# A change to a kernel

A Trainium2 kernel in raw Bass. Each change is traced through the code before it is run; then its result is given, and at the end why.

## The inputs

From the reference program:

~~~python
kernel_name = 'mk_conv_seq_d1_conv_nchw512_04e874'
_drawn_inputs = setup_inputs
def setup_inputs(seed: int = 0):
    np.random.seed(seed)
    _w = jnp.asarray
    def _rec_inputs():
        import jax
        import jax.numpy as jnp
        _gk = jax.random.key(seed)
        x = 7.22e-05 + 1 * jax.random.normal(jax.random.fold_in(_gk, 1), (16, 512, 32, 32), jnp.float32)
        return x
    x = _rec_inputs()
    def _L0_conv_setup():
        import jax, jax.numpy as jnp
        import numpy as np
        NUM_GROUPS = 32
        EPS = 1e-06
        def group_norm(x, gamma, beta):
            B, C, H, W = x.shape
            xg = x.reshape(B, NUM_GROUPS, C // NUM_GROUPS, H, W)
            mean = xg.mean(axis=(2, 3, 4), keepdims=True)
            var = xg.var(axis=(2, 3, 4), keepdims=True)
            xn = ((xg - mean) * jax.lax.rsqrt(var + EPS)).reshape(B, C, H, W)
            return xn * gamma[None, :, None, None] + beta[None, :, None, None]
        def conv1x1(x, w, b):
            return jnp.einsum('bchw,oc->bohw', x, w) + b[None, :, None, None]
        key = jax.random.key(seed)
        B, C, H, W = (16, 512, 32, 32)
        ks = jax.random.split(key, 12)
        s = 1.0 / np.sqrt(C)
        return {'x': jax.random.normal(ks[0], (B, C, H, W), dtype=jnp.float32), 'gn_gamma': jnp.ones((C,), dtype=jnp.float32), 'gn_beta': jnp.zeros((C,), dtype=jnp.float32), 'wq': jax.random.normal(ks[1], (C, C), dtype=jnp.float32) * s, 'bq': jnp.zeros((C,), dtype=jnp.float32), 'wk': jax.random.normal(ks[2], (C, C), dtype=jnp.float32) * s, 'bk': jnp.zeros((C,), dtype=jnp.float32), 'wv': jax.random.normal(ks[3], (C, C), dtype=jnp.float32) * s, 'bv': jnp.zeros((C,), dtype=jnp.float32), 'wp': jax.random.normal(ks[4], (C, C), dtype=jnp.float32) * s, 'bp': jnp.zeros((C,), dtype=jnp.float32)}
    _L0_conv_all = _L0_conv_setup()
    _L0_conv_in = {k: v for k, v in _L0_conv_all.items() if k in ('gn_gamma', 'gn_beta', 'wq', 'bq', 'wk', 'bk', 'wv', 'bv', 'wp', 'bp', )}
    del _L0_conv_all
    return {
        "x": x,
        "L0_conv_gn_gamma": _L0_conv_in["gn_gamma"],
        "L0_conv_gn_beta": _L0_conv_in["gn_beta"],
        "L0_conv_wq": _L0_conv_in["wq"],
        "L0_conv_bq": _L0_conv_in["bq"],
        "L0_conv_wk": _L0_conv_in["wk"],
        "L0_conv_bk": _L0_conv_in["bk"],
        "L0_conv_wv": _L0_conv_in["wv"],
        "L0_conv_bv": _L0_conv_in["bv"],
        "L0_conv_wp": _L0_conv_in["wp"],
        "L0_conv_bp": _L0_conv_in["bp"],
    }
def setup_inputs(seed=0):
    import zlib
    import numpy as np
    out = dict(_drawn_inputs(seed))
    spreads = {'L0_conv_gn_gamma': (1.0, 0.551),
     'L0_conv_gn_beta': (0.0, 0.1),
     'L0_conv_bq': (0.0, 0.8),
     'L0_conv_bk': (0.0, 0.8),
     'L0_conv_bv': (0.0, 0.1),
     'L0_conv_bp': (0.0, 0.1)}
    factors = {}
    for name, (base, spread) in spreads.items():
        noise = np.random.default_rng([zlib.crc32(name.encode()), seed]).standard_normal(out[name].shape)
        drawn = base * np.exp(spread * noise) if base else spread * noise
        out[name] = jnp.asarray(drawn.astype(out[name].dtype))
    for name, factor in factors.items():
        out[name] = (out[name] * factor).astype(out[name].dtype)
    return out
~~~

## The kernel

This version passes the check below. Parts that the changes do not touch are left out, as marked.

~~~python
from contextlib import ExitStack
import numpy as np
import concourse.bass as bass
from concourse import mybir
F32 = mybir.dt.float32
F32R = mybir.dt.float32r
ALU = mybir.AluOpType
# ... lines 8 to 14 stand in the diff
    NT = N // P
    HN = N // 2
    TH = NT // 2
    GROUP = C // 32
    EPS = 1e-6
    SCALE = float(C) ** -0.5
# ... lines 21 to 46 stand in the diff
    with ctx:
        def sb(name, shape, dt=F32):
            return ctx.enter_context(nc.sbuf_tensor(name, shape, dt))
        def sem(name):
            return ctx.enter_context(nc.semaphore(name))
        x_in = sb("x_in", [P, 2, N])
        xn_hi = [sb(f"xn_hi{p}", [P, KC, N], F32R) for p in range(2)]
# ... lines 54 to 70 stand in the diff
        u_bias = sb("u_bias", [P, KC])
        k_row = sb("k_row", [P, KC])
        o_bias = sb("o_bias", [P, KC])
# ... lines 74 to 77 left out
        t_bias = sb("t_bias", [P, 2, NT])
# ... lines 79 to 92 left out
        neg_shift = sb("neg_shift", [P, 2])
        row_sum = sb("row_sum", [P, 2])
        row_inv = sb("row_inv", [P, 2])
        with ExitStack() as early:
            w_q, w_k, w_v, w_pt = [early.enter_context(nc.sbuf_tensor(n, [P, KC, C], F32))
                                   for n in ("w_q", "w_k", "w_v", "w_pt")]
            x_0 = early.enter_context(nc.sbuf_tensor("x_0", [P, KC, N], F32))
            bias_dot = early.enter_context(nc.sbuf_tensor("bias_dot", [P, 3, C], F32))
        v_hi = sb("v_hi", [P, NT, C], F32R)
        v_lo = sb("v_lo", [P, NT, C], F32R)
# ... lines 103 to 122 stand in the diff
        s_uhi = sem("s_uhi")
        s_vhi = sem("s_vhi")
        s_exp = sem("s_exp")
        s_pthi = sem("s_pthi")
        s_free = sem("s_free")
        s_bias = sem("s_bias")
        s_bn = sem("s_bn")
        s_mv = sem("s_mv")
        s_mom1_hi = sem("s_mom1_hi")
        s_mom1 = sem("s_mom1")
# ... lines 133 to 136 left out
        s_mom2 = sem("s_mom2")
# ... lines 138 to 145 left out
        s_colout = sem("s_colout")
        s_max = sem("s_max")
# ... lines 148 to 153 stand in the diff
            return ap[bass.ds(b, 1), chunk * P:(chunk + 1) * P, n0:n0 + n].rearrange("a p i -> p (a i)")
        @block.sync
        def _(sp):
            def load_pair(b, pair):
                for j in range(2):
# ... lines 159 to 198 stand in the diff
            def step(instruction):
                instruction.then_inc(s_const, 1)
                done[0] += 1
# ... lines 202 to 213 stand in the diff
            pool.wait_ge(s_const, made)
            made = step(nc.gpsimd.affine_select(out=blocks, in_=blocks, compare_op=ALU.is_ge, fill=0.0, base=GROUP - 1,
                                                pattern=[[GROUP, P // GROUP], [0, GROUP]], channel_multiplier=-1))
# ... lines 217 to 219 left out
            for m in range(1 - NQ, NQ):
                made = step(nc.gpsimd.affine_select(out=diagonals, in_=diagonals, compare_op=ALU.not_equal, fill=1.0,
                                                    base=Q * m, pattern=[[-1, P]], channel_multiplier=1))
# ... lines 223 to 239 left out
        def _(pe):
            def product(acc, left_hi, left_lo, right_hi, right_lo, n, inc):
                for k in range(n):
                    nc.tensor.matmul(acc, left_hi(k), right_hi(k), start=(k == 0), stop=False)
                    nc.tensor.matmul(acc, left_hi(k), right_lo(k), start=False, stop=False)
# ... lines 245 to 282 stand in the diff
                            pix = slice(jh * HN, (jh + 1) * HN)
# ... lines 284 to 344 stand in the diff
                last.then_inc(s_acc, 1)
            pe.wait_ge(s_const, CONST_STEPS)
            pe.wait_ge(s_wq, 16)
            pe.wait_ge(s_wk, 16)
# ... lines 349 to 364 stand in the diff
                if j == 2:
# ... lines 366 to 372 stand in the diff
            body(B - 2, 0, True, False)
            body(B - 1, 1, False, False)
        @block.scalar
        def _(act):
            def split_x(b, p, chunk, src):
                act.wait_ge(s_y, KC * b + chunk + 1)
                nc.scalar.activation(xn_hi[p][:, chunk, :], src, ACT.Identity,
# ... lines 380 to 424 stand in the diff
            for g in range(KC):
                if g < 2:
# ... lines 427 to 430 left out
            for g in range(KC):
                split_u(g, *early_turn("U", g))
            for j in range(NT):
# ... lines 434 to 439 stand in the diff
            body(B - 2, 0, True, False)
            body(B - 1, 1, False, False)
        @block.vector
        def _(dve):
            def moments(src, k):
                for n in range(2):
                    last = nc.vector.bn_stats(bn[:, k, n * BN_OUT:(n + 1) * BN_OUT], src[:, n * HN:(n + 1) * HN])
                last.then_inc(s_bn, 1)
            def pair_moments(b, pair, j):
                dve.wait_ge(s_x[j], 16 * (set_of(b, pair)))
                moments(x_in[:, j, :], j)
            def aggregate(n):
                for k in range(n):
                    last = nc.vector.bn_aggr(mv[:, k, :], bn[:, k, :])
                last.then_inc(s_mv, 1)
            def split_moment(src, s, n, s_hi, s_lo):
                nc.vector.tensor_copy(mom[:, 0:n], src).then_inc(s_hi, 1)
                dve.wait_ge(s_hi, s + 1)
                nc.vector.tensor_tensor(mom[:, n:2 * n], src, mom[:, 0:n].bitcast(F32), ALU.subtract).then_inc(s_lo, 1)
            def split_mean(s, n):
                dve.wait_ge(s_mv, s + 1)
# ... lines 461 to 467 stand in the diff
                dve.wait_ge(s_free, at + 1)
                nc.vector.tensor_tensor(dev[:, 0:n], mv[:, 0:n, 0], mean[:, 0:n], ALU.subtract).then_inc(s_dev, 1)
                dve.wait_ge(s_dev, s + 1)
                nc.vector.tensor_tensor(sq[:, 0:n], dev[:, 0:n], dev[:, 0:n], ALU.mult).then_inc(s_sq, 1)
                dve.wait_ge(s_sq, s + 1)
                nc.vector.tensor_tensor(ex[:, 0:n], sq[:, 0:n], mv[:, 0:n, 1], ALU.add).then_inc(s_ex, 1)
                dve.wait_ge(s_ex, s + 1)
                split_moment(ex[:, 0:n], s, n, s_mom2_hi, s_mom2)
            def centre(s, n, k0, src):
                dve.wait_ge(s_rstd, s + 1)
                nc.vector.tensor_tensor(gain[:, 0:n], rstd[:, 0:n], vec[:, GAMMA, k0:k0 + n], ALU.mult).then_inc(s_gain, 1)
# ... lines 479 to 488 left out
            def add_kdot(b, chunk, src):
# ... lines 490 to 492 left out
                else:
                    dve.wait_ge(s_kdot, KC * b + chunk)
                    nc.vector.scalar_tensor_tensor(out=kdot[:], in0=src,
                                                   scalar=k_row[:, chunk:chunk + 1], in1=kdot[:], op0=ALU.mult,
                                                   op1=ALU.add).then_inc(s_kdot, 1)
            def partial_sums(n, src, width):
# ... lines 499 to 501 left out
                nc.vector.tensor_copy(col_hi[:, 0:width], kdot_q[:, 0:width]).then_inc(s_colhi, 1)
                dve.wait_ge(s_colhi, n + 1)
                nc.vector.tensor_tensor(col_lo[:, 0:width], kdot_q[:, 0:width], col_hi[:, 0:width].bitcast(F32),
                                        ALU.subtract).then_inc(s_collo, 1)
            def image_sums(b):
                dve.wait_ge(s_kdot, KC * b + KC)
                partial_sums(b + 2, kdot[:], N // Q)
            def read_columns(n, dst, width):
# ... lines 510 to 526 stand in the diff
                nc.vector.tensor_reduce(row_max[:, t % 2:t % 2 + 1], ps_e[:, t % 2, :], AX.X, ALU.max).then_inc(s_max, 1)
                dve.wait_ge(s_max, NT * b + t + 1)
                nc.vector.scalar_tensor_tensor(out=neg_shift[:, t % 2:t % 2 + 1], in0=row_max[:, t % 2:t % 2 + 1],
                                               scalar=t_bias[:, p, t:t + 1], in1=t_bias[:, p, t:t + 1], op0=ALU.add,
                                               op1=ALU.subtract, reverse1=True).then_inc(s_shift, 1)
            def normalise(b, t):
# ... lines 533 to 576 stand in the diff
                    centre(s, 2, 2 * pair, x_in)
                    split_x(bs, ps, 2 * pair, x_in[:, 0, :])
                for g in range(KC):
                    result(b, h, g, *at("O", h, g))
                    if stats and g == 0:
                        add_kdot(bs, 2 * pair, x_in[:, 0, :])
                        split_x(bs, ps, 2 * pair + 1, x_in[:, 1, :])
                    if stats and g == 1:
# ... lines 585 to 600 stand in the diff
                for k in range(KC):
                    if k == 0:
                        nc.vector.tensor_scalar(bias_dot[:, which, :], weight[:, 0, :], vec[:, column, 0:1], None,
                                                ALU.mult).then_inc(s_bdot, 1)
                    else:
                        dve.wait_ge(s_bdot, KC * which + k)
                        nc.vector.scalar_tensor_tensor(out=bias_dot[:, which, :], in0=weight[:, k, :],
                                                       scalar=vec[:, column, k:k + 1], in1=bias_dot[:, which, :],
                                                       op0=ALU.mult, op1=ALU.add).then_inc(s_bdot, 1)
# ... lines 610 to 637 left out
            dve.wait_ge(s_colout, 1)
            nc.vector.tensor_scalar(k_row[:], columns[:, 1, :], SCALE, None, ALU.mult).then_inc(s_bias, 1)
            nc.vector.tensor_scalar(u_bias[:], columns[:, 0, :], SCALE, None, ALU.mult).then_inc(s_bias, 1)
            nc.vector.tensor_tensor(k_tmp[:, 0, :], vec[:, BQ, :], vec[:, BK, :], ALU.mult).then_inc(s_bias, 1)
            dve.wait_ge(s_bias, 1)
            nc.vector.tensor_tensor(k_tmp[:, 1, :], k_row[:], vec[:, BETA, :], ALU.mult).then_inc(s_bias, 1)
            dve.wait_ge(s_bias, 4)
            nc.vector.tensor_reduce(k_sum[:], k_tmp[:], AX.X, ALU.add).then_inc(s_bias, 1)
            dve.wait_ge(s_bias, 5)
            nc.vector.scalar_tensor_tensor(out=k_const[:], in0=k_sum[:, 0:1], scalar=SCALE, in1=k_sum[:, 1:2],
                                           op0=ALU.mult, op1=ALU.add).then_inc(s_bias, 1)
            split_weight(m_hi, m_lo, 2, 1.0, KC + 2, *early_turn("M", 2))
# ... lines 650 to 661 stand in the diff
            aggregate(2)
            split_mean(1, 2)
            read_columns(1, columns[:, 0, :], KC)
            dve.wait_ge(s_colout, 2)
# ... lines 666 to 672 stand in the diff
                    spread(1, 2, *early_turn("S1", 1))
                if j == 4:
                    image_sums(0)
                if j == 5:
                    gathered(var, 2, *early_turn("S2", 1))
            centre(1, 2, 0, x_in)
            read_columns(2, t_bias[:, 0, :], NT)
# ... lines 680 to 685 stand in the diff
            body(B - 2, 0, True, False)
            body(B - 1, 1, False, False)
def kernel(**inputs):
# ... lines 689 to 694 left out
    arrays = {
# ... lines 696 to 698 left out
        "wv": np.ascontiguousarray(inputs["L0_conv_wv"]),
        "wp_t": np.ascontiguousarray(np.asarray(inputs["L0_conv_wp"]).T),
        "vecs": np.ascontiguousarray(np.stack(columns, axis=1)),
    }
# ... lines 703 to 708 stand in the diff
~~~

## The check

Each version is built for the chip and then run in the instruction-level simulator with its race detector on. The run must end, and the outputs must be finite and agree with the reference within bounds. A version can fail by a data race, a semaphore race, a deadlock, NaN or inf, wrong values, a read of memory that it has not written, or a refusal by the build. The simulator fills memory that was never written with NaN and refuses most reads of bytes that still belong to an earlier tile.

## Change 1, to the kernel above

~~~diff
--- before.py
+++ after.py
@@ -8,7 +8,7 @@
 ACT = mybir.ActivationFunctionType
 AX = mybir.AxisListType
 GAMMA, BETA, BQ, BK, BV, BP = range(6)
-def build(nc, x, wq, wk, wv, wpt, vecs, out):
+def build(nc, x, wq, wk, wv, wpt, vecs, scratch, out):
     B, C, N = x.shape
     P = 128
     KC = C // P
@@ -21,26 +21,27 @@
     BN_OUT = 6
     Q = 32
     NQ = P // Q
-    CONST_STEPS = 17
+    CONST_STEPS = 15
+    BANKS = 4
     def image_turns(has_next, has_next2):
-        return ([("S1", 0), ("S2", 0)] * has_next + [("U", 1, g) for g in range(KC)] + [("O", 0, g) for g in range(KC)]
-                + [("S1", 1), ("S2", 1)] * has_next2
-                + [("U", 0, g) for g in range(KC)] * has_next + [("O", 1, g) for g in range(KC)]
-                + [("V", j) for j in range(NT)] * has_next)
+        return ([("U", 1, 0), ("U", 1, 1)] + [("S1", 0)] * has_next + [("U", 1, 2), ("U", 1, 3)] + [("S2", 0)] * has_next
+                + [("O", 0, g) for g in range(KC)]
+                + [("U", 0, 0), ("U", 0, 1)] * has_next + [("S1", 1)] * has_next2 + [("U", 0, 2), ("U", 0, 3)] * has_next
+                + [("S2", 1)] * has_next2 + [("O", 1, g) for g in range(KC)] + [("V", j) for j in range(NT)] * has_next)
     TURNS = len(image_turns(True, True))
     FIRST = {what: n for n, what in enumerate(
         [("G", 0), ("G", 1), ("G", 2), ("S1", 0), ("G", 3), ("S2", 0)] + [("M", g) for g in range(KC)]
         + [("U", g) for g in range(KC)] + [("V", 0), ("V", 1), ("V", 2), ("S1", 1), ("V", 3), ("V", 4), ("V", 5),
                                            ("S2", 1), ("V", 6), ("V", 7)])}
-    assert TURNS % 2 == 0 and len(FIRST) % 2 == 0
+    assert TURNS % BANKS == 0 and len(FIRST) % BANKS == 0
     def turns(b, has_next=True, has_next2=True):
         start = len(FIRST) + TURNS * b
         if isinstance(b, int) and b == B - 1:
             start += len(image_turns(True, False)) - TURNS
         table = {what: n for n, what in enumerate(image_turns(has_next, has_next2))}
-        return lambda *what: (start + table[what], table[what] % 2)
+        return lambda *what: (start + table[what], table[what] % BANKS)
     def early_turn(*what):
-        return FIRST[what], FIRST[what] % 2
+        return FIRST[what], FIRST[what] % BANKS
     def set_of(b, pair):
         return 2 * b + pair - 1
     ctx = ExitStack()
@@ -54,17 +55,18 @@
         xn_lo = [sb(f"xn_lo{p}", [P, KC, N], F32R) for p in range(2)]
         u_hi = sb("u_hi", [P, KC, HN], F32R)
         u_lo = sb("u_lo", [P, KC, HN], F32R)
-        prob = sb("prob", [P, 2, N])
+        prob = sb("prob", [P, N])
+        blocks_out = sb("blocks_out", [P, NQ, NT, Q])
+        blocks_in = sb("blocks_in", [P, NQ, NT, Q])
         g_hi = sb("g_hi", [P, KC, C], F32R)
         g_lo = sb("g_lo", [P, KC, C], F32R)
         m_hi = sb("m_hi", [P, KC, C], F32R)
         m_lo = sb("m_lo", [P, KC, C], F32R)
-        res = sb("res", [P, KC, HN])
+        res = sb("res", [P, 2, HN])
         kdot = sb("kdot", [P, N])
         kdot_q = sb("kdot_q", [P, N // Q])
         col_hi = sb("col_hi", [P, N // Q], F32R)
         col_lo = sb("col_lo", [P, N // Q], F32R)
-        ident = sb("ident", [P, P])
         avg = sb("avg", [P, P], F32R)
         same = sb("same", [P, P], F32R)
         vec = sb("vec", [P, 6, KC])
@@ -103,20 +105,20 @@
         pt_hi = sb("pt_hi", [P, NT, HN], F32R)
         pt_lo = sb("pt_lo", [P, NT, HN], F32R)
         ps_e = ctx.enter_context(nc.psum_tensor("ps_e", [P, 2, N], F32))
-        ps_t = ctx.enter_context(nc.psum_tensor("ps_t", [P, N], F32))
-        ps_a = ctx.enter_context(nc.psum_tensor("ps_a", [P, 2, HN], F32))
+        ps_a = ctx.enter_context(nc.psum_tensor("ps_a", [P, BANKS, HN], F32))
         s_vec = sem("s_vec")
         s_wq, s_wk, s_wv, s_wpt = sem("s_wq"), sem("s_wk"), sem("s_wv"), sem("s_wpt")
         s_x0 = [sem(f"s_x0{k}") for k in range(KC)]
         s_x = [sem(f"s_x{j}") for j in range(2)]
-        s_res = [sem(f"s_res{g}") for g in range(KC)]
-        s_out = [sem(f"s_out{g}") for g in range(KC)]
+        s_res = [sem(f"s_res{g}") for g in range(2)]
+        s_out = [sem(f"s_out{g}") for g in range(2)]
+        s_spill = sem("s_spill")
+        s_fetch = sem("s_fetch")
         s_const = sem("s_const")
         s_var_eps = sem("s_var_eps")
         s_rstd = sem("s_rstd")
         s_acc = sem("s_acc")
         s_e = sem("s_e")
-        s_t = sem("s_t")
         s_col = sem("s_col")
         s_whi = sem("s_whi")
         s_xhi = sem("s_xhi")
@@ -148,6 +150,7 @@
         s_shift = sem("s_shift")
         s_inv = sem("s_inv")
         s_p = sem("s_p")
+        s_blocks = sem("s_blocks")
         s_ptlo = sem("s_ptlo")
         block = ctx.enter_context(nc.Block())
         def image_rows(ap, b, chunk, n0, n):
@@ -159,40 +162,69 @@
                     if not (isinstance(b, int) and b == 1 and pair == 0):
                         sp.wait_ge(s_kdot, KC * b + 2 * pair + j - 1)
                     sp.dma_start(x_in[:, j, :], image_rows(x, b, 2 * pair + j, 0, N)).then_inc(s_x[j], 16)
-            def load_residual(b, h):
+            def load_residual(b, h, g):
+                n = 2 * b + h
+                if not (isinstance(b, int) and b == 0 and h == 0 and g < 2):
+                    sp.wait_ge(s_out[g % 2], 16 * (2 * n + g // 2))
+                sp.dma_start(res[:, g % 2, :], image_rows(x, b, g, h * HN, HN)).then_inc(s_res[g % 2], 16)
+            def store(b, h, g, at):
+                sp.wait_ge(s_free, at("O", h, g)[0] + 1)
+                sp.dma_start(image_rows(out, b, g, h * HN, HN), res[:, g % 2, :]).then_inc(s_out[g % 2], 16)
+            def spill(b, t):
+                sp.wait_ge(s_blocks, NT * b + t + 1)
+                for q in range(NQ):
+                    sp.dma_start(scratch[t, :, :, q, :].rearrange("r b e -> b r e"),
+                                 blocks_out[q * Q:(q + 1) * Q, :, :, :].rearrange("b r t a -> b r (t a)")
+                                 ).then_inc(s_spill, 16)
+            def fetch(b, t):
+                tiles, spilled = NT * b + t, 16 * NQ * (NT * b + t + 1)
+                if not isinstance(b, int):
+                    tiles, spilled = nc.sync.snap(tiles), nc.sync.snap(spilled)
+                sp.wait_ge(s_spill, spilled)
+                if not (isinstance(b, int) and b == 0 and t == 0):
+                    sp.wait_ge(s_ptlo, tiles)
+                sp.dma_start(blocks_in[:].rearrange("p q t a -> p (q t a)"),
+                             scratch[t].rearrange("r b q e -> (r b) (q e)")).then_inc(s_fetch, 16)
+            def half(b, h, at, tiles, load):
+                for n, (bt, t) in enumerate(tiles):
+                    spill(bt, t)
+                    if n < 3:
+                        fetch(bt, t)
                 for g in range(KC):
-                    if not (isinstance(b, int) and b == 0 and h == 0):
-                        sp.wait_ge(s_out[g], 16 * (2 * b + h))
-                    sp.dma_start(res[:, g, :], image_rows(x, b, g, h * HN, HN)).then_inc(s_res[g], 16)
-            def store(b, h, at):
-                for g in range(KC):
-                    sp.wait_ge(s_free, at("O", h, g)[0] + 1)
-                    sp.dma_start(image_rows(out, b, g, h * HN, HN), res[:, g, :]).then_inc(s_out[g], 16)
+                    store(b, h, g, at)
+                    if g < 2:
+                        load_residual(b, h, g + 2)
+                if len(tiles) == 4:
+                    fetch(*tiles[3])
+                if load:
+                    load_pair(*load)
             def body(b, has_next, has_next2):
                 at = turns(b, has_next, has_next2)
-                store(b, 0, at)
-                if has_next2:
-                    load_pair(b + 2, 0)
-                load_residual(b, 1)
-                store(b, 1, at)
-                if has_next2:
-                    load_pair(b + 2, 1)
+                half(b, 0, at, [(b, 2), (b, 3), (b, 4), (b, 5)], (b + 2, 0) if has_next2 else None)
+                for g in range(2):
+                    load_residual(b, 1, g)
+                half(b, 1, at, [(b, 6), (b, 7)] + [(b + 1, 0), (b + 1, 1)] * has_next, (b + 2, 1) if has_next2 else None)
                 if has_next:
-                    load_residual(b + 1, 0)
+                    for g in range(2):
+                        load_residual(b + 1, 0, g)
             sp.dma_start(vec[:], vecs).then_inc(s_vec, 16)
             sp.dma_start(w_q[:], wq.rearrange("(k p) c -> p k c", p=P)).then_inc(s_wq, 16)
             for k in range(KC):
                 sp.dma_start(x_0[:, k, :], image_rows(x, 0, k, 0, N)).then_inc(s_x0[k], 16)
             load_pair(1, 0)
-            load_residual(0, 0)
+            for g in range(2):
+                load_residual(0, 0, g)
             load_pair(1, 1)
+            for t in range(2):
+                spill(0, t)
+                fetch(0, t)
             with nc.sync.Fori(0, B // 2 - 1) as i:
                 for p in range(2):
                     body(2 * i + p, True, True)
             body(B - 2, True, False)
             body(B - 1, False, False)
-            for g in range(KC):
-                sp.wait_ge(s_out[g], 16 * 2 * B)
+            for g in range(2):
+                sp.wait_ge(s_out[g], 16 * 4 * B)
         @block.gpsimd
         def _(pool):
             done = [0]
@@ -202,12 +234,9 @@
                 return done[0]
             step(nc.gpsimd.memset(eps[:], EPS))
             step(nc.gpsimd.memset(half_neg[:], -0.5))
-            step(nc.gpsimd.memset(ident[:], 0.0))
             step(nc.gpsimd.memset(kdot[:, 0:P], 1.0 / GROUP))
             made = step(nc.gpsimd.memset(kdot[:, P:2 * P], 0.0))
             pool.wait_ge(s_const, made)
-            step(nc.gpsimd.affine_select(out=ident[:], in_=ident[:], compare_op=ALU.not_equal, fill=1.0, base=0,
-                                         pattern=[[-1, P]], channel_multiplier=1))
             blocks = kdot[:, 0:P].rearrange("p (g c) -> p g c", c=GROUP)
             made = step(nc.gpsimd.affine_select(out=blocks, in_=blocks, compare_op=ALU.is_ge, fill=0.0, base=0,
                                                 pattern=[[-GROUP, P // GROUP], [0, GROUP]], channel_multiplier=1))
@@ -245,38 +274,44 @@
                     last = nc.tensor.matmul(acc, left_lo(k), right_hi(k), start=False, stop=(k == n - 1))
                 last.then_inc(inc, 1)
             def bank(index):
-                return ps_a[:, index % 2, :]
+                return ps_a[:, index, :]
             def u_turn(b, p, h, g, at, index):
                 pe.wait_ge(s_xlo, KC * b + KC)
-                pe.wait_ge(s_free, at - 1)
+                pe.wait_ge(s_free, at - BANKS + 1)
                 cols = slice(g * P, (g + 1) * P)
                 pix = slice(h * HN, (h + 1) * HN)
                 product(bank(index), lambda k: g_hi[:, k, cols], lambda k: g_lo[:, k, cols],
                         lambda k: xn_hi[p][:, k, pix], lambda k: xn_lo[p][:, k, pix], KC, s_acc)
             def v_turn(p, j, at, index):
-                pe.wait_ge(s_free, at - 1)
+                pe.wait_ge(s_free, at - BANKS + 1)
                 pix = slice(j * P, (j + 1) * P)
                 product(bank(index), lambda k: xn_hi[p][:, k, pix], lambda k: xn_lo[p][:, k, pix],
                         lambda k: m_hi[:, k, :], lambda k: m_lo[:, k, :], KC, s_acc)
             def o_turn(b, h, g, at, index):
                 pe.wait_ge(s_ptlo, NT * b + TH * h + TH)
-                pe.wait_ge(s_free, at - 1)
+                pe.wait_ge(s_free, at - BANKS + 1)
                 cols = slice(g * P, (g + 1) * P)
                 product(bank(index), lambda j: v_hi[:, j, cols], lambda j: v_lo[:, j, cols],
                         lambda j: pt_hi[:, j, :], lambda j: pt_lo[:, j, :], NT, s_acc)
             def column_sums(n, width):
                 pe.wait_ge(s_collo, n + 1)
-                if isinstance(n, int) and n:
-                    pe.wait_ge(s_colout, n)
-                nc.tensor.matmul(ps_t[:, 0:width], same[:], col_hi[:, 0:width], start=True, stop=False)
-                nc.tensor.matmul(ps_t[:, 0:width], same[:], col_lo[:, 0:width], start=False, stop=True).then_inc(s_col, 1)
+                out_ps = ps_e[:, 0, 0:width]
+                nc.tensor.matmul(out_ps, same[:], col_hi[:, 0:width], start=True, stop=False)
+                nc.tensor.matmul(out_ps, same[:], col_lo[:, 0:width], start=False, stop=True).then_inc(s_col, 1)
             def average(waited, s, n, at, index):
                 pe.wait_ge(waited, s + 1)
-                pe.wait_ge(s_free, at - 1)
+                if not isinstance(at, int) or at >= BANKS:
+                    pe.wait_ge(s_free, at - BANKS + 1)
                 nc.tensor.matmul(bank(index)[:, 0:2 * n], avg[:], mom[:, 0:2 * n], start=True, stop=True).then_inc(s_acc, 1)
-            def scores(b, p, t):
+            def scores(b, p, t, u_turns=None):
+                if t == 0:
+                    pe.wait_ge(s_colout, b + 3)
+                if not (isinstance(b, int) and b == 0 and t < 2):
+                    pe.wait_ge(s_exp, NT * b + t - 1)
                 tile = slice(t % TH * P, (t % TH + 1) * P)
                 for k in range(KC):
+                    if u_turns:
+                        pe.wait_ge(s_free, u_turns[k] + 1)
                     for left, right, start, stop in ((u_hi, xn_hi[p], k == 0, False), (u_hi, xn_lo[p], False, False),
                                                      (u_lo, xn_hi[p], False, k == KC - 1)):
                         for jh in range(2):
@@ -284,61 +319,42 @@
                             last = nc.tensor.matmul(ps_e[:, t % 2, pix], left[:, k, tile], right[:, k, pix],
                                                     start=start, stop=stop)
                 last.then_inc(s_e, 1)
-            def transposes(b, t):
-                pe.wait_ge(s_p, NT * b + t + 1)
-                if t % TH:
-                    pe.wait_ge(s_ptlo, NT * b + t)
-                for j in range(NT):
-                    cols = slice(j * P, (j + 1) * P)
-                    last = nc.tensor.transpose(ps_t[:, cols], prob[:, t % 2, cols], ident[:])
-                last.then_inc(s_t, 1)
             def body(b, p, has_next, has_next2):
                 at = turns(b, has_next, has_next2)
-                scores(b, p, 0)
-                scores(b, p, 1)
-                transposes(b, 0)
                 scores(b, p, 2)
-                transposes(b, 1)
-                if has_next:
-                    average(s_mom1, set_of(b + 1, 1), 2, *at("S1", 0))
                 scores(b, p, 3)
-                transposes(b, 2)
+                for g in range(KC):
+                    u_turn(b, p, 1, g, *at("U", 1, g))
+                    if has_next and g == 1:
+                        average(s_mom1, set_of(b + 1, 1), 2, *at("S1", 0))
+                scores(b, p, 4, [at("U", 1, g)[0] for g in range(KC)])
                 if has_next:
                     average(s_mom2, set_of(b + 1, 1), 2, *at("S2", 0))
-                for g in range(KC):
-                    u_turn(b, p, 1, g, *at("U", 1, g))
-                    if g == KC - 2:
-                        transposes(b, 3)
+                scores(b, p, 5)
                 for g in range(KC):
                     o_turn(b, 0, g, *at("O", 0, g))
-                scores(b, p, 4)
+                scores(b, p, 6)
+                scores(b, p, 7)
                 if has_next:
-                    column_sums(b + 3, N // Q)
-                scores(b, p, 5)
-                if has_next:
-                    pe.wait_ge(s_colout, b + 4)
-                transposes(b, 4)
-                scores(b, p, 6)
-                transposes(b, 5)
-                if has_next2:
-                    average(s_mom1, set_of(b + 2, 0), 2, *at("S1", 1))
-                scores(b, p, 7)
-                transposes(b, 6)
-                if has_next2:
-                    average(s_mom2, set_of(b + 2, 0), 2, *at("S2", 1))
-                for g in range(KC):
-                    if has_next:
+                    for g in range(KC):
                         u_turn(b + 1, 1 - p, 0, g, *at("U", 0, g))
-                    if g == KC - 2:
-                        transposes(b, 7)
+                        if has_next2 and g == 1:
+                            average(s_mom1, set_of(b + 2, 0), 2, *at("S1", 1))
+                        if g == 2:
+                            pe.wait_ge(s_exp, NT * b + NT - 1)
+                            column_sums(b + 3, N // Q)
+                    scores(b + 1, 1 - p, 0, [at("U", 0, g)[0] for g in range(KC)])
+                    if has_next2:
+                        average(s_mom2, set_of(b + 2, 0), 2, *at("S2", 1))
+                    scores(b + 1, 1 - p, 1)
                 for g in range(KC):
                     o_turn(b, 1, g, *at("O", 1, g))
                 if has_next:
                     for j in range(NT):
                         v_turn(1 - p, j, *at("V", j))
-            def weight_product(left, right, g, index):
-                if index >= 2:
-                    pe.wait_ge(s_free, index - 1)
+            def weight_product(left, right, g, at, index):
+                if at >= BANKS:
+                    pe.wait_ge(s_free, at - BANKS + 1)
                 for k in range(KC):
                     last = nc.tensor.matmul(bank(index), left[:, k, g * P:(g + 1) * P], right[:, k, :],
                                             start=(k == 0), stop=(k == KC - 1))
@@ -349,16 +365,17 @@
             for g in range(KC):
                 if g == 3:
                     average(s_mom1, 0, KC, *early_turn("S1", 0))
-                weight_product(w_q, w_k, g, FIRST[("G", g)])
+                weight_product(w_q, w_k, g, *early_turn("G", g))
             average(s_mom2, 0, KC, *early_turn("S2", 0))
             pe.wait_ge(s_wv, 16)
             pe.wait_ge(s_wpt, 16)
             for g in range(KC):
-                weight_product(w_v, w_pt, g, FIRST[("M", g)])
+                weight_product(w_v, w_pt, g, *early_turn("M", g))
                 if g == 1:
                     column_sums(0, 2 * C // Q)
             for g in range(KC):
                 u_turn(0, 0, 0, g, *early_turn("U", g))
+            pe.wait_ge(s_colout, 1)
             column_sums(1, C // Q)
             for j in range(NT):
                 v_turn(0, j, *early_turn("V", j))
@@ -366,7 +383,10 @@
                     average(s_mom1, 1, 2, *early_turn("S1", 1))
                 if j == 5:
                     average(s_mom2, 1, 2, *early_turn("S2", 1))
+            pe.wait_ge(s_colout, 2)
             column_sums(2, N // Q)
+            scores(0, 0, 0)
+            scores(0, 0, 1)
             with nc.tensor.Fori(0, B // 2 - 1) as i:
                 for p in range(2):
                     body(2 * i + p, p, True, True)
@@ -380,45 +400,55 @@
                                      bias=vec[:, BETA, chunk:chunk + 1]).then_inc(s_xhi, 1)
             def split_u(g, at, index):
                 act.wait_ge(s_acc, at + 1)
-                nc.scalar.activation(u_hi[:, g, :], ps_a[:, index % 2, :], ACT.Identity,
+                nc.scalar.activation(u_hi[:, g, :], ps_a[:, index, :], ACT.Identity,
                                      bias=u_bias[:, g:g + 1]).then_inc(s_uhi, 1)
             def split_v(j, at, index):
                 act.wait_ge(s_acc, at + 1)
-                nc.scalar.activation(v_hi[:, j, :], ps_a[:, index % 2, :], ACT.Copy).then_inc(s_vhi, 1)
+                nc.scalar.activation(v_hi[:, j, :], ps_a[:, index, :], ACT.Copy).then_inc(s_vhi, 1)
             def exponent(b, t):
                 act.wait_ge(s_shift, NT * b + t + 1)
-                nc.scalar.activation(prob[:, t % 2, :], ps_e[:, t % 2, :], ACT.Exp, bias=neg_shift[:, t % 2:t % 2 + 1],
+                nc.scalar.activation(prob[:], ps_e[:, t % 2, :], ACT.Exp, bias=neg_shift[:, t % 2:t % 2 + 1],
                                      accum_out=row_sum[:, t % 2:t % 2 + 1]).then_inc(s_exp, 1)
             def split_pt(b, t):
-                act.wait_ge(s_t, NT * b + t + 1)
+                act.wait_ge(s_fetch, 16 * (NT * b + t + 1))
                 cols = slice(t % TH * P, (t % TH + 1) * P)
-                nc.scalar.activation(pt_hi[:, :, cols], ps_t[:].rearrange("p (j i) -> p j i", i=P),
-                                     ACT.Copy).then_inc(s_pthi, 1)
-            def half(b, h, at, u_half, u_turns, chunks):
-                for t in range(TH * h, TH * h + TH):
-                    if t % TH:
-                        split_pt(b, t - 1)
-                    exponent(b, t)
+                nc.scalar.activation(pt_hi[:, :, cols].rearrange("p t (q a) -> p t q a", a=Q),
+                                     blocks_in[:].rearrange("p q t a -> p t q a"), ACT.Copy).then_inc(s_pthi, 1)
+            def half(b, h, at, tiles, next_split, u_turns, chunks):
+                if next_split:
+                    split_pt(*next_split)
+                exponent(*tiles[0])
+                exponent(*tiles[1])
                 for g in range(KC):
+                    if g == KC - 1:
+                        split_pt(*tiles[0])
                     if u_turns:
-                        split_u(g, *at("U", u_half, g))
-                    if g == KC - 2:
-                        split_pt(b, TH * h + TH - 1)
+                        split_u(g, *at("U", 1 - h, g))
+                split_pt(*tiles[1])
+                for tile in tiles[2:]:
+                    exponent(*tile)
                 for bx, px, chunk in chunks:
                     split_x(bx, px, chunk, x_in[:, chunk % 2, :])
+                act.wait_ge(s_acc, at("O", h, KC - 1)[0] + 1)
+                if len(tiles) == 4:
+                    split_pt(*tiles[2])
             def body(b, p, has_next, has_next2):
                 at = turns(b, has_next, has_next2)
-                half(b, 0, at, 1, True, [(b + 1, 1 - p, c) for c in (2, 3)] if has_next else [])
-                half(b, 1, at, 0, has_next, [(b + 2, p, c) for c in (0, 1)] if has_next2 else [])
+                half(b, 0, at, [(b, 2), (b, 3), (b, 4), (b, 5)], None, True,
+                     [(b + 1, 1 - p, c) for c in (2, 3)] if has_next else [])
+                half(b, 1, at, [(b, 6), (b, 7)] + [(b + 1, 0), (b + 1, 1)] * has_next, (b, 5), has_next,
+                     [(b + 2, p, c) for c in (0, 1)] if has_next2 else [])
                 if has_next:
                     for j in range(NT):
                         split_v(j, *at("V", j))
+                        if j == 1:
+                            split_pt(b + 1, 1)
             act.dma_start(w_k[:], wk.rearrange("(k p) c -> p k c", p=P)).then_inc(s_wk, 16)
             act.dma_start(w_v[:], wv.rearrange("(k p) c -> p k c", p=P)).then_inc(s_wv, 16)
             act.dma_start(w_pt[:], wpt.rearrange("(k p) c -> p k c", p=P)).then_inc(s_wpt, 16)
             def split_weight(dst, g, scale, at, index):
                 act.wait_ge(s_acc, at + 1)
-                nc.scalar.activation(dst[:, g, :], ps_a[:, index % 2, :], ACT.Copy, scale=scale).then_inc(s_whi, 1)
+                nc.scalar.activation(dst[:, g, :], ps_a[:, index, :], ACT.Copy, scale=scale).then_inc(s_whi, 1)
             for g in range(KC):
                 split_weight(g_hi, g, SCALE, *early_turn("G", g))
             act.wait_ge(s_vec, 16)
@@ -434,6 +464,10 @@
                 split_v(j, *early_turn("V", j))
             for j in range(2):
                 split_x(1, 1, j, x_in[:, j, :])
+            exponent(0, 0)
+            exponent(0, 1)
+            split_pt(0, 0)
+            split_pt(0, 1)
             with nc.scalar.Fori(0, B // 2 - 1) as i:
                 for p in range(2):
                     body(2 * i + p, p, True, True)
@@ -461,7 +495,7 @@
                 split_moment(mv[:, 0:n, 0], s, n, s_mom1_hi, s_mom1)
             def gathered(dst, n, at, index):
                 dve.wait_ge(s_acc, at + 1)
-                nc.vector.tensor_reduce(dst[:, 0:n], ps_a[:, index % 2, 0:2 * n].rearrange("p (s k) -> p k s", s=2),
+                nc.vector.tensor_reduce(dst[:, 0:n], ps_a[:, index, 0:2 * n].rearrange("p (s k) -> p k s", s=2),
                                         AX.X, ALU.add).then_inc(s_free, 1)
             def spread(s, n, at, index):
                 gathered(mean, n, at, index)
@@ -510,17 +544,17 @@
                 dve.wait_ge(s_col, n + 1)
                 for q in range(NQ):
                     rows = slice(q * Q, (q + 1) * Q)
-                    last = nc.vector.tensor_copy(dst[rows, :], ps_t[rows, 0:NQ * width].rearrange(
+                    last = nc.vector.tensor_copy(dst[rows, :], ps_e[rows, 0, 0:NQ * width].rearrange(
                         "p (j q) -> p j q", q=NQ)[:, :, q])
                 last.then_inc(s_colout, 1)
             def split_u(b, h, g, index):
                 dve.wait_ge(s_uhi, 2 * KC * b + KC * h + g + 1)
-                nc.vector.scalar_tensor_tensor(out=u_lo[:, g, :], in0=ps_a[:, index % 2, :], scalar=u_bias[:, g:g + 1],
+                nc.vector.scalar_tensor_tensor(out=u_lo[:, g, :], in0=ps_a[:, index, :], scalar=u_bias[:, g:g + 1],
                                                in1=u_hi[:, g, :].bitcast(F32), op0=ALU.add,
                                                op1=ALU.subtract).then_inc(s_free, 1)
             def split_v(b, j, index):
                 dve.wait_ge(s_vhi, NT * b + j + 1)
-                nc.vector.tensor_tensor(v_lo[:, j, :], ps_a[:, index % 2, :], v_hi[:, j, :].bitcast(F32),
+                nc.vector.tensor_tensor(v_lo[:, j, :], ps_a[:, index, :], v_hi[:, j, :].bitcast(F32),
                                         ALU.subtract).then_inc(s_free, 1)
             def shift(b, p, t):
                 dve.wait_ge(s_e, NT * b + t + 1)
@@ -533,44 +567,64 @@
                 dve.wait_ge(s_exp, NT * b + t + 1)
                 nc.vector.reciprocal(row_inv[:, t % 2:t % 2 + 1], row_sum[:, t % 2:t % 2 + 1]).then_inc(s_inv, 1)
                 dve.wait_ge(s_inv, NT * b + t + 1)
-                nc.vector.tensor_scalar(prob[:, t % 2, :], prob[:, t % 2, :], row_inv[:, t % 2:t % 2 + 1], None,
-                                        ALU.mult).then_inc(s_p, 1)
+                nc.vector.tensor_scalar(prob[:], prob[:], row_inv[:, t % 2:t % 2 + 1], None, ALU.mult).then_inc(s_p, 1)
+            def transpose_blocks(b, t):
+                if not (isinstance(b, int) and b == 0 and t == 0):
+                    dve.wait_ge(s_spill, 16 * NQ * (NT * b + t))
+                dve.wait_ge(s_p, NT * b + t + 1)
+                nc.vector.transpose(blocks_out[:].rearrange("p q t a -> p t q a"),
+                                    prob[:].rearrange("p (t q a) -> p t q a", q=NQ, a=Q)).then_inc(s_blocks, 1)
             def split_pt(b, t):
                 dve.wait_ge(s_pthi, NT * b + t + 1)
                 cols = slice(t % TH * P, (t % TH + 1) * P)
-                nc.vector.tensor_tensor(pt_lo[:, :, cols], ps_t[:].rearrange("p (j i) -> p j i", i=P),
-                                        pt_hi[:, :, cols].bitcast(F32), ALU.subtract).then_inc(s_ptlo, 1)
+                nc.vector.tensor_tensor(pt_lo[:, :, cols].rearrange("p t (q a) -> p t q a", a=Q),
+                                        blocks_in[:].rearrange("p q t a -> p t q a"),
+                                        pt_hi[:, :, cols].rearrange("p t (q a) -> p t q a", a=Q).bitcast(F32),
+                                        ALU.subtract).then_inc(s_ptlo, 1)
             def result(b, h, g, at, index):
                 dve.wait_ge(s_acc, at + 1)
-                dve.wait_ge(s_res[g], 16 * (2 * b + h + 1))
-                nc.vector.scalar_tensor_tensor(out=res[:, g, :], in0=ps_a[:, index % 2, :], scalar=o_bias[:, g:g + 1],
-                                               in1=res[:, g, :], op0=ALU.add, op1=ALU.add).then_inc(s_free, 1)
-            def half(b, p, h, at, stats, u_of, keys):
+                dve.wait_ge(s_res[g % 2], 16 * (4 * b + 2 * h + g // 2 + 1))
+                nc.vector.scalar_tensor_tensor(out=res[:, g % 2, :], in0=ps_a[:, index, :], scalar=o_bias[:, g:g + 1],
+                                               in1=res[:, g % 2, :], op0=ALU.add, op1=ALU.add).then_inc(s_free, 1)
+            def half(b, p, h, at, tiles, next_split, stats, u_of):
                 s = set_of(*stats) if stats else None
-                for n in range(TH):
-                    t = TH * h + n
-                    shift(b, p, t)
-                    if n:
-                        split_pt(b, t - 1)
-                    if stats and n < 2:
-                        pair_moments(*stats, n)
-                    if stats and n == 1:
-                        dve.wait_ge(s_bn, 2 * s + 4)
-                    if stats and n == 3:
+                def softmax(n, split=None, moment=None):
+                    bt, pt, t = tiles[n]
+                    shift(bt, pt, t)
+                    if split:
+                        split_pt(*split)
+                    if moment is not None:
+                        pair_moments(*stats, moment)
+                        if moment == 1:
+                            dve.wait_ge(s_bn, 2 * s + 4)
+                    normalise(bt, t)
+                    return bt, t
+                transpose_blocks(*softmax(0, split=next_split, moment=0 if stats else None))
+                last = softmax(1, moment=1 if stats else None)
+                if stats:
+                    aggregate(2)
+                    split_mean(s, 2)
+                if u_of:
+                    split_u(*u_of, 0, at("U", 1 - h, 0)[1])
+                transpose_blocks(*last)
+                if u_of:
+                    split_u(*u_of, 1, at("U", 1 - h, 1)[1])
+                if stats:
+                    spread(s, 2, *at("S1", h))
+                if u_of:
+                    split_u(*u_of, 2, at("U", 1 - h, 2)[1])
+                    if h == 1:
+                        read_columns(b + 3, t_bias[:, 1 - p, :], NT)
+                split_pt(tiles[0][0], tiles[0][2])
+                if u_of:
+                    split_u(*u_of, 3, at("U", 1 - h, 3)[1])
+                if len(tiles) == 4:
+                    transpose_blocks(*softmax(2, split=(tiles[1][0], tiles[1][2])))
+                    if stats:
                         gathered(var, 2, *at("S2", h))
-                    normalise(b, t)
-                    if keys and n == 0:
-                        read_columns(b + 3, t_bias[:, 1 - p, :], NT)
-                    if stats and n == 1:
-                        aggregate(2)
-                        split_mean(s, 2)
-                    if stats and n == 2:
-                        spread(s, 2, *at("S1", h))
-                for g in range(KC):
-                    if u_of:
-                        split_u(*u_of, g, at("U", 1 - h, g)[1])
-                    if g == KC - 2:
-                        split_pt(b, TH * h + TH - 1)
+                    transpose_blocks(*softmax(3))
+                else:
+                    split_pt(tiles[1][0], tiles[1][2])
                 if stats:
                     bs, pair = stats
                     ps = (1 - p) if h == 0 else p
@@ -585,16 +639,21 @@
                         add_kdot(bs, 2 * pair + 1, x_in[:, 1, :])
                     if stats and g == 2 and pair == 1:
                         image_sums(bs)
+                if len(tiles) == 4:
+                    split_pt(tiles[2][0], tiles[2][2])
             def body(b, p, has_next, has_next2):
                 at = turns(b, has_next, has_next2)
-                half(b, p, 0, at, (b + 1, 1) if has_next else None, (b, 1), False)
-                half(b, p, 1, at, (b + 2, 0) if has_next2 else None, (b + 1, 0) if has_next else None, has_next)
+                half(b, p, 0, at, [(b, p, t) for t in (2, 3, 4, 5)], None, (b + 1, 1) if has_next else None, (b, 1))
+                half(b, p, 1, at, [(b, p, 6), (b, p, 7)] + [(b + 1, 1 - p, 0), (b + 1, 1 - p, 1)] * has_next, (b, 5),
+                     (b + 2, 0) if has_next2 else None, (b + 1, 0) if has_next else None)
                 if has_next:
                     for j in range(NT):
                         split_v(b + 1, j, at("V", j)[1])
+                        if j == 1:
+                            split_pt(b + 1, 1)
             def split_weight(dst_hi, dst_lo, g, scale, n, at, index):
                 dve.wait_ge(s_whi, n + 1)
-                nc.vector.scalar_tensor_tensor(out=dst_lo[:, g, :], in0=ps_a[:, index % 2, :], scalar=scale,
+                nc.vector.scalar_tensor_tensor(out=dst_lo[:, g, :], in0=ps_a[:, index, :], scalar=scale,
                                                in1=dst_hi[:, g, :].bitcast(F32), op0=ALU.mult,
                                                op1=ALU.subtract).then_inc(s_free, 1)
             def bias_product(which, weight, column):
@@ -650,12 +709,12 @@
             split_weight(m_hi, m_lo, 3, 1.0, KC + 3, *early_turn("M", 3))
             dve.wait_ge(s_wpt, 16)
             bias_product(2, w_pt, BV)
-            split_u(0, 0, 0, FIRST[("U", 0)])
-            split_u(0, 0, 1, FIRST[("U", 1)])
+            split_u(0, 0, 0, early_turn("U", 0)[1])
+            split_u(0, 0, 1, early_turn("U", 1)[1])
             dve.wait_ge(s_bdot, 3 * KC)
             partial_sums(1, bias_dot[:, 2, :], C // Q)
-            split_u(0, 0, 2, FIRST[("U", 2)])
-            split_u(0, 0, 3, FIRST[("U", 3)])
+            split_u(0, 0, 2, early_turn("U", 2)[1])
+            split_u(0, 0, 3, early_turn("U", 3)[1])
             for j in range(2):
                 pair_moments(1, 0, j)
             dve.wait_ge(s_bn, KC + 2)
@@ -666,7 +725,7 @@
             nc.vector.tensor_tensor(o_bias[:], columns[:, 0, :], vec[:, BP, :], ALU.add).then_inc(s_bias, 1)
             dve.wait_ge(s_bias, 6)
             for j in range(NT):
-                split_v(0, j, FIRST[("V", j)])
+                split_v(0, j, early_turn("V", j)[1])
                 if j < KC:
                     add_kdot(0, j, x_0[:, j, :])
                 if j == 2:
@@ -680,6 +739,12 @@
             for j in range(2):
                 split_x(1, 1, j, x_in[:, j, :])
                 add_kdot(1, j, x_in[:, j, :])
+            for t in range(2):
+                shift(0, 0, t)
+                normalise(0, t)
+                transpose_blocks(0, t)
+            for t in range(2):
+                split_pt(0, t)
             with nc.vector.Fori(0, B // 2 - 1) as i:
                 for p in range(2):
                     body(2 * i + p, p, True, True)
@@ -703,6 +768,7 @@
     nc = bacc.Bacc("TRN2", target_bir_lowering=False, num_devices=1)
     args = [nc.dram_tensor(n, a.shape, mybir.dt.from_np(a.dtype), kind="ExternalInput").ap() for n, a in arrays.items()]
     out = nc.dram_tensor("out", (b, c, h * w), F32, kind="ExternalOutput").ap()
-    build(nc, *args, out)
+    scratch = nc.dram_tensor("scratch", (h * w // 128, 4, 32, 4, h * w // 4), F32, kind="Internal").ap()
+    build(nc, *args, scratch, out)
     result = run_bass_kernel_spmd(nc, [arrays], core_ids=[0])
     return result.results[0]["out"].reshape(b, c, h, w)
~~~

### Trace

1. The diff, in order.
- `build` gains `scratch`; `CONST_STEPS` goes to 15; `BANKS = 4`; `image_turns` is reordered; the bank becomes `table[what] % BANKS`.
- `prob` becomes single, `blocks_out`/`blocks_in` are new, `res` has two slots, `ident` and `ps_t` go, `ps_a` has four banks.
- New semaphores are `s_spill`, `s_fetch`, `s_blocks`; `s_t` goes; `s_res`/`s_out` shrink to two.
- SP gains `spill`, `fetch`, `half`. Pool loses two constant steps.
- PE drops `transposes`, puts column sums in `ps_e[:, 0]`, and waits `s_free >= at - BANKS + 1`.
- ACT and DVE read the fetched blocks; DVE gains `transpose_blocks`; tiles 0 and 1 of the next image move into the previous body.
- The host adds an Internal DRAM tensor.

2. Space. Per partition: `prob` loses 4096 bytes, `res` 4096 and `ident` 512; the two block buffers add 4096 each, so the net is -512. PSUM: `ps_e` is 2 x 1024 fp32, four banks; `ps_a` is 4 x 512 fp32, four banks; eight in all. Two `step` calls were removed, 17 to 15. It fits.

3. Is the DRAM transpose right? `transpose_blocks` puts prob[32q+a, 128t+32r+c] at blocks_out[32q+c, r, t, a]. `spill` sends that to scratch[tile, r, c, q, (t a)]. `fetch` gives partition 32r+c the entries (q, t, a), and `split_pt` views `pt_hi` as `p t (q a)`. That is key 128t+32r+c by row 32q+a, the wanted transpose. The Trainium skill's vector page gives 32x32 transposes from SBUF to SBUF; it does not settle the fp32 4-D form.

4. Are the spill and fetch counts clean? Tile t makes four increments of 16. `transpose_blocks(b, t)` waits `16 * NQ * (NT * b + t)`, so tile 1 waits for 64, and no second tile's spill starts earlier. `fetch` waits for 64(t+1) before reading. Fetch n waits `s_ptlo >= n`, so `blocks_in` has been read and only one fetch is in flight. Full counts therefore stand for landed data. Reuse of `scratch[t]` by the next image follows the old fetch through `s_fetch`, `s_pthi`, the DVE queue and `s_blocks`.

5. Can single `prob` be overwritten early? `exponent(t+1)` waits `s_shift`, and DVE issues `shift(t+1)` after `transpose_blocks(t)` everywhere: inside `half` (7 before next 0 included), across halves (5 before 6, next 1 before 2), and at the start. VectorE is a strict FIFO and its next operation follows the pipe flush, so the later increment covers the earlier read.

6. Does the new order deadlock? First half of b=0: SP spills and fetches tile 2, spills 3, then fetch 3 needs `s_ptlo >= 3`, given by DVE `split_pt(tiles[0])`, which needs ACT's `split_pt` placed after three U splits at the latest. Scores 4 need all four U turns freed, which DVE does before `softmax(2)`. Fetch 4 needs split 3, done inside that `softmax`. The O turns need `s_ptlo >= 4`. Tile 4's split follows O on both engines, fetch 5 follows the stores, and split 5 opens the second half. No cycle appears. In the second half the same pattern runs with tiles 6, 7, next 0 and next 1; next 1 is split after V1, and V3 onward only waits for earlier frees.

7. Residual slots: half n, group g waits `s_out[g % 2] >= 16 * (2n + g // 2)`, exactly the earlier stores on the slot. `result` waits `4 * b + 2 * h + g // 2 + 1` loads. These match.

8. Column sums in `ps_e[:, 0]`: PE waits `s_exp >= NT * b + 7`, so tile 6 has left slot 0. `scores(b + 1, ..., 0)` waits `s_colout >= b + 4`, the count after read n=b+3. At the start, waits of 1, 2 and 3 separate the sums. Closed.

9. Now the rotation of `ps_a`. `len(FIRST)` is 24 and `TURNS` is 2+1+2+1+4+2+1+2+1+4+8 = 28; both divide by 4. For a middle image b, the start is 24+28b, so global turn and table index agree modulo 4, and `at - BANKS + 1` frees turn `at - 4`, the bank's previous user. What about the last image? `turns` subtracts `len(image_turns(True, False)) - TURNS`, with the former 26. For b = 15 the start is 24+420-2 = 442, which is 2 modulo 4, while the bank is still `table[what] % BANKS`, beginning at 0. The assert does not test 26.

10. Follow the boundary. Image 14 starts at 416. Its short table holds U1 and two statistics turns (0 to 5), O0 (6 to 9), U0 (10 to 13), O1 (14 to 17), V0 to V7 (18 to 25). So V4, V5, V6, V7 are turns 438 to 441, in banks 2, 3, 0, 1. Image 15's U(1,0) is turn 442 with table index 0, bank 0. It waits `s_free >= 439`, meaning turns through 438, V4, are freed. Bank 0 was last used by V6, turn 440, whose free would need 441. Similarly U(1,1), turn 443 in bank 1, waits for V5 while V7 owns that bank.

11. Does another wait order U(1,0) after the V6 readers? PE goes V7, `scores(15, 2)`, `scores(15, 3)`, then U(1,0). Those scores wait `s_exp` at 121 and 122, exponents of tiles 0 and 1 of image 15; ACT issues both before any V split. `s_xlo >= 64` concerns splits of image 15's x, made earlier still. The waits of V7 itself reach V3. The `u_turns` waits belong to scores 4, which come later. So nothing orders ACT's `v_hi` read and DVE's `v_lo` read of bank 0 before PE's new matmul. Two long scores tiles stand between them, so in time the read may usually be over, but that is timing and not an order. The PSUM page requires bank accesses by two engines to be guarded.

12. Remaining places: the `at` indices of the statistics turns and the DVE free order (U0, U1, S1, U2, U3, S2, O) follow the table, so `s_free` counts turns correctly. Inside image 15 the offset is constant, so later reuse at distance four is right. For b = 14 the missing S turns keep table and count aligned.

13. Weighing: layout, counts and liveness hold. The fault is the last image's bank rotation: PE writes `ps_a` banks 0 and 1 while V6 and V7 of the previous turn sequence may still be read, with no wait between. The forecast is a data race on PSUM; should the detector go by time alone, the intervening scores could hide it.

Verdict before the run: it fails with a data race (chance of passing: 12 in 100).

### Result

The version failed with a data race.

~~~text
PsumBankConflict: PSUM bank conflict (core 0): PE WRITE(ps_a) and the earlier Activation READ(ps_a) both use PSUM bank 4, partitions 0-31, and nothing orders them: the earlier instruction is Activation instruction #570 and engine PE is only synchronized with Activation instructions through #568.
Prior Instruction I-4146 : ACT Activation wait:S[s_acc]>=441 out=[dt.float32r@v_hi_set+3072:[[4096, 128], [1, 512]]] in=[dt.float32@ps_a_set:[[2048, 128], [1, 512]], 0, 1, 0] func=ActivationFunctionType.Copy  update:S[s_vhi]++1
Current Instruction I-3315 :  PE Matmult wait:S[s_free]>=439 out=[dt.float32@ps_a_set:[[2048, 128], [1, 512]]] in=[dt.float32r@xn_hi1_set+512:[[4096, 128], [1, 512]], dt.float32r@g_hi_set:[[2048, 128], [1, 128]]] start_tensor_calc=True stop_tensor_calc=False tile_size=(128, 128) tile_position=(0, 0) 
~~~

## Trying a fix

Steps 9 to 11 found it: the message's PE write waits `s_free` >= 439, while the unordered Activation read waits `s_acc` >= 441, hence V6, turn 440. `turns` must rotate banks by the global turn; its -2 offset has to reach the bank too.

~~~diff
--- before.py
+++ after.py
@@ -37,8 +37,9 @@
     def turns(b, has_next=True, has_next2=True):
         start = len(FIRST) + TURNS * b
+        offset = 0
         if isinstance(b, int) and b == B - 1:
-            start += len(image_turns(True, False)) - TURNS
+            offset = len(image_turns(True, False)) - TURNS
         table = {what: n for n, what in enumerate(image_turns(has_next, has_next2))}
-        return lambda *what: (start + table[what], table[what] % BANKS)
+        return lambda *what: (start + offset + table[what], (offset + table[what]) % BANKS)
     def early_turn(*what):
         return FIRST[what], FIRST[what] % BANKS
~~~

Image 15's turn 442 moves to bank 2, whose previous user is V4, turn 438, exactly what `s_free` >= 439 covers. Every later turn shifts alike, and PE, ACT and DVE all take the bank from `at`, so they agree. Turn counts, space and looped images are unchanged. The remaining risk is a fault hidden behind this one, in the tail of image 15 or in the final values; the recounted waits there close. Chance of passing: 88 in 100.

The patched version passed the check.

The run confirms the bank rotation as the fault and ends with no further race in the simulator; the patched version was not run on a chip. The patch cures the fault: `s_free` >= 439 now names the previous user of the bank written. It adds no wait, gives up no overlap and keeps the whole change. Every turn's bank comes from `turns` or `early_turn`, and the printed code shows no other place to mend.

## Why change 1 failed

The wait on `s_free` guards a bank only if it reaches at least the turn that used that bank last; here no other wait orders that turn's readers before the write. The detector's message carries the deciding rule, and the Trainium skill's PSUM page also requires guarding PSUM by bank and quadrant. The starting kernel had the same offset of -2 with two banks, and -2 is 0 modulo 2, so parity protected it. Harm on a chip is possible but unclear: two scores tiles stand between, so the reads may be over by then.

The trace in hindsight. The forecast before the run was right, and steps 9 to 11 decided it. The message's PSUM bank 4 is `ps_a` bank 0, because `ps_e` fills the first four banks.

Two steps are false in their words. Step 9 has `turns` subtract `len(image_turns(True, False)) - TURNS`; the code adds that difference, which is -2, so the 442 it computes is right. Step 5 has "its next operation follows the pipe flush"; the Trainium skill's vector page adds that a next operation which is not held starts earlier, so the flush proves no such order. The patched version keeps those `prob` lines and met no race in the simulator.

Step 3's doubt about the fp32 4-D transpose is settled for build and simulator only, by the patched version. The second clash named, U(1,1) at turn 443 against V7 in bank 1, was not reported; the patched version lacks it, since U(1,1) takes bank 3 after V5.

To carry over. When a ring of PSUM banks changes size, recheck every irregular offset in the turn count modulo the new size, the shortened last image included. The wait must reach at least the turn that last used the bank named by the index, unless something else orders that turn's readers before the write.
